# A change to a kernel

A Trainium2 kernel in raw Bass. Each change is traced through the code before it is run; then its result is given, and at the end why.

## The inputs

The reference program's inputs, by name, type and shape:

~~~text
x: float32 [8, 256, 256]
ctx_1024: float32 [8, 256, 256]
mask_Bx1x1xS2_ik0: int32 [8, 1, 1, 256]
L0_attn_w_qkv: float32 [256, 768]
L0_attn_w_out: float32 [256, 256]
L0_attn_bandha_gate: float32 [16, 8]
L0_xattn_Wq: float32 [256, 256]
L0_xattn_bq: float32 [256]
L0_xattn_Wk: float32 [256, 256]
L0_xattn_bk: float32 [256]
L0_xattn_Wv: float32 [256, 256]
L0_xattn_bv: float32 [256]
L0_xattn_Wo: float32 [256, 256]
L0_xattn_bo: float32 [256]
L0_ffn_Wr: float32 [256, 8]
L0_ffn_W1: float32 [8, 256, 1024]
L0_ffn_W2: float32 [8, 1024, 256]
~~~

## The kernel

This version passes the check below. Parts that the changes do not touch are left out, as marked.

~~~python
from contextlib import ExitStack
import concourse.bass as bass
from concourse import mybir
F32 = mybir.dt.float32
BF16 = mybir.dt.bfloat16
F16 = mybir.dt.float16
I32 = mybir.dt.int32
ALU = mybir.AluOpType
ACT = mybir.ActivationFunctionType
X = mybir.AxisListType.X
PMAX = bass.bass_isa.ReduceOp.max
P = 128
B, S, D = 8, 256, 256
H, HD = 16, 16
KT = D // P
TT = S // P
E, F = 8, 1024
# ... lines 18 to 21 left out
TOP = 2
NT = B * TT
TILE = 256
BLOCKS = B * S * TOP // P + E - 1
ALL_PAIRS = BLOCKS // 2
SINGLES = E + 1
PAIRS = (BLOCKS - SINGLES) // 2
SPLIT = ALL_PAIRS - PAIRS
NTILE = PAIRS + SINGLES
COLUMNS = ALL_PAIRS + SINGLES
assert 2 * PAIRS + SINGLES == BLOCKS and SINGLES - E <= 2 * SPLIT
ROOM = B * S + TILE
# ... lines 34 to 38 left out
G = P // HD
# ... lines 40 to 71 left out
def wait(eng, sem, value):
    if value <= 0:
        return
    eng.wait_ge(sem, value)
class Steps:
    def __init__(self, eng, sem, per_batch, batch):
        self.eng, self.sem, self.count, self.end = eng, sem, batch * per_batch, per_batch
        self.n = 0
    def link(self, instruction):
        self.n += 1
        assert self.n <= self.end
        instruction.then_inc(self.sem, 1)
        wait(self.eng, self.sem, self.count + self.n)
    def done(self):
        assert self.n == self.end
class Router:
# ... lines 88 to 98 stand in the diff
        self.scale = sb("scale", [P, E, 2], F32)
        self.expert_no = sb("expert_no", [P, E], F32)
        self.owner_f = sb("owner_f", [P, COLUMNS], F32)
        self.tile_scale = sb("tile_scale", [P, 2, COLUMNS], F32)
        self.odd = sb("odd", [P, E], F32)
        self.odd_rank = sb("odd_rank", [P, E], F32)
        self.odds = sb("odds", [P, 1], F32)
        def sem(n):
            return ctx.enter_context(nc.semaphore(n))
        self.raw1 = sb("raw1", [P, 2, KT * F], F32)
        self.xin = sb("xin", [P, 2, TILE // P, D], F32)
# ... lines 110 to 115 stand in the diff
        self.tile_no = sb("tile_no", [P, COLUMNS], F32)
        self.tiles = sb("tiles", [P, E], F32)
        self.first = sb("first", [P, E], F32)
        self.behind = sb("behind", [P, E], F32)
        self.rest = sb("rest", [P, E], I32)
        self.owner = sb("owner", [P, COLUMNS], I32)
# ... lines 122 to 128 stand in the diff
        def sb(n, shape, dt):
            return ctx.enter_context(nc.sbuf_tensor(f"{name}_{n}", shape, dt))
        self.name, self.cross = name, cross
        def sem(n):
            return ctx.enter_context(nc.semaphore(f"{name}_{n}"))
# ... lines 134 to 229 left out
        R = Router(nc, outer)
# ... lines 231 to 235 left out
def attention(nc, ctx, R, x, ctx_in, mask, w_q1, w_k1, w_v1, w_o1, gate_raw, wqT, bq, wkT, bk, wvT, bv,
              woT, bo, w_r, w_1, w_2):
    def sb(n, shape, dt):
        return ctx.enter_context(nc.sbuf_tensor(n, shape, dt))
    def sem(n):
        return ctx.enter_context(nc.semaphore(n))
# ... lines 242 to 248 left out
    more = sb("more", [P, E, B * S // TILE], F32)
    before = sb("before", [P, E, E], F32)
    passed = sb("passed", [P, ALL_PAIRS, E], F32)
    skipped = sb("skipped", [P, ALL_PAIRS, E], F32)
    owner_f = R.owner_f
    start = sb("start", [P, ALL_PAIRS], F32)
    some = sb("some", [P, ALL_PAIRS], F32)
    source_f = R.source_f
    rows_i = sb("rows_i", [P, B * S // TILE], I32)
    tile_no_i = sb("tile_no_i", [P, COLUMNS], I32)
# ... lines 259 to 263 left out
    expert_no_i = sb("expert_no_i", [P, E], I32)
    x2, zeros, below = R.x2, R.zeros, R.below
# ... lines 266 to 272 left out
    eq = sb("eq", [P, TT, E, E], F32)
    rank = sb("rank", [P, TT, E], F32)
    chosen = sb("chosen", [P, TT, E], BF16)
# ... lines 276 to 282 stand in the diff
    pm = ctx.enter_context(nc.psum_tensor("pm", [P, 2, 512], F32))
    ps = ctx.enter_context(nc.psum_tensor("ps", [P, 2, 512], F32))
    pv = ctx.enter_context(nc.psum_tensor("pv", [P, 2, 512], F32))
    mrow_i = stage[0:B, 0:S].bitcast(I32)
    mrow = stage[0:B, S:2 * S]
    mres = stage[0:B, 2 * S:3 * S]
    mparts = stage[0:B, 3 * S:3 * S + 3 * S // 2].bitcast(BF16).rearrange("b (s t) -> b s t", s=3)
    mparts_d = nc.dram_tensor("mask_parts", (3, B, S), BF16, kind="Internal").ap()
# ... lines 291 to 300 left out
    mask_written = sem("mask_written")
# ... lines 302 to 317 left out
    chosen_ready = sem("chosen_ready")
    places_full = sem("places_full")
    places_read = sem("places_read")
# ... lines 321 to 327 stand in the diff
    block = ctx.enter_context(nc.Block())
    def schedule(iteration):
        for i in range(B + 2):
            iteration(i, i % 2)
    def has(i, shift):
        return 0 <= i + shift < B
    @block.sync
    def _(sp):
# ... lines 336 to 339 left out
        def load_bias(dst, src):
            for half in range(KT):
                with nc.allow_non_contiguous_dma(reason="once, 1 KB"):
# ... lines 343 to 347 left out
        def stack(T, b, par, split, parts, of, dst, stacked):
            wait(sp, split, b + 1)
            wait(sp, st_full, T.through(b - 2))
            for place, part in enumerate(of):
                rows = dst[HD * place:HD * (place + 1), par].rearrange("f (g k) t -> f g (k t)", g=G)
                sp.dma_start(rows, parts[:, part].rearrange("p k t -> p (k t)")).then_inc(stacked, 16)
# ... lines 354 to 372 left out
        load_bias(C.bk, bk)
        sp.dma_start(C.bv[:], bv.partition_broadcast(P)).then_inc(C.wts_in, 16)
# ... lines 375 to 386 stand in the diff
                wait(sp, st_full, C.through(b - 2))
                if i == 1:
                    sp.wait_ge(const_ready, 2)
                    sp.wait_ge(mask_written, 16)
                rows = mparts_d[:, b, :].unsqueeze(1).to_broadcast((3, H, S))
                sp.dma_start(C.ks[STACK:STACK + MASK_ROWS, 1 - odd], rows).then_inc(mask_stacked, 16)
# ... lines 393 to 397 left out
            if i == 0:
                sp.wait_ge(dve_setup, 1)
                sp.dma_start(mparts_d.rearrange("s b t -> b s t"), mparts[:]).then_inc(mask_written, 16)
# ... lines 401 to 410 left out
            if i == B:
                sp.wait_ge(rest_ready, 1)
                for e in range(E):
                    row = sp.value_load(R.rest[0:1, e:e + 1], min_val=0, max_val=E * ROOM - P - S)
                    sp.dma_start(R.xs_d[bass.ds(row, P + S)].rearrange("(n p) d -> p n d", p=P),
                                 R.zeros[:].unsqueeze(1).to_broadcast((P, (P + S) // P, D))).then_inc(room_cleared, 16)
        schedule(iteration)
        sp.wait_ge(owner_ready, 1)
        sp.wait_ge(largest_ready, 2 * E)
        sp.wait_ge(placed, 5)
# ... lines 421 to 427 stand in the diff
        setup.link(pool.memset(identf[:], 0.0))
        setup.link(pool.affine_select(out=identf[:], in_=identf[:], compare_op=ALU.not_equal, fill=1.0, base=0,
                                      pattern=[[-1, P]], channel_multiplier=1))
# ... lines 431 to 433 left out
        setup.link(pool.affine_select(out=identb[:], in_=identb[:], compare_op=ALU.not_equal, fill=1.0, base=0,
                                      pattern=[[-1, P]], channel_multiplier=1))
        setup.link(pool.affine_select(out=tri_qk[:], in_=tri_qk[:], compare_op=ALU.is_ge, fill=CAUSAL_FILL,
                                      base=0, pattern=[[-1, P]], channel_multiplier=1))
        setup.link(pool.affine_select(out=tri_kq[:], in_=tri_kq[:], compare_op=ALU.is_ge, fill=CAUSAL_FILL,
                                      base=0, pattern=[[1, P]], channel_multiplier=-1))
        setup.link(pool.memset(zeros[:], 0.0))
        setup.link(pool.memset(R.run[:], 0.0))
        setup.link(pool.memset(below[:], 1.0))
        setup.link(pool.affine_select(out=below[:], in_=below[:], compare_op=ALU.is_gt, fill=0.0, base=0,
                                      pattern=[[1, E], [-1, E]], channel_multiplier=0))
        setup.link(pool.memset(all_ones[:], 1.0))
        setup.link(pool.affine_select(out=upper[:], in_=all_ones[:], compare_op=ALU.is_gt, fill=0.0, base=0,
                                      pattern=[[1, P]], channel_multiplier=-1))
        setup.link(pool.iota(rows_i[:], pattern=[[TILE, B * S // TILE]], base=P, channel_multiplier=0))
# ... lines 449 to 454 stand in the diff
        setup.link(pool.tensor_copy(R.room[:], R.room_i[:]))
        pool.drain().then_inc(const_ready, 1)
# ... lines 457 to 463 left out
        def split_q(T, b):
# ... lines 465 to 468 left out
            c.link(pool.tensor_tensor(T.qf[:], T.qf[:], T.qp[:, 0], ALU.subtract))
            c.link(pool.tensor_copy(T.qp[:, 1], T.qf[:]))
            c.done()
            pool.tensor_tensor(T.qp[:, 2], T.qf[:], T.qp[:, 1], ALU.subtract).then_inc(T.q_split, 1)
        def split_k(T, b):
# ... lines 474 to 477 left out
            c.link(pool.tensor_tensor(T.kf[:], T.kf[:], T.keep.unsqueeze(1).to_broadcast((P, KT, S)), ALU.mult))
            c.link(pool.tensor_copy(T.kp[:, 0], T.kf[:]))
            c.link(pool.tensor_tensor(T.kf[:], T.kf[:], T.kp[:, 0], ALU.subtract))
            c.link(pool.tensor_copy(T.kp[:, 1], T.kf[:]))
            c.done()
            pool.tensor_tensor(T.kp[:, 2], T.kf[:], T.kp[:, 1], ALU.subtract).then_inc(T.k_split, 1)
        pool.wait_ge(C.wts_in, 16 * 11)
        def iteration(i, odd):
# ... lines 486 to 493 left out
            if has(i, -1):
                wait(pool, A.ln_done, i)
                wait(pool, C.res_done, i - 1)
                pool.tensor_tensor(C.res[:], A.out[:], C.bo[:].unsqueeze(1).to_broadcast((P, TT, D)), ALU.add)\
                    .then_inc(C.res_copied, 1)
            if i == B:
                pool.wait_ge(largest_ready, 2 * E)
                pool.partition_all_reduce(largest_all[:], largest[:], P, PMAX).then_inc(largest_all_ready, 1)
            if has(i, -2):
                wait(pool, slot_ready, i - 1)
                if i - 2 == B - 1:
                    pool.wait_ge(room_cleared, 16 * E)
                for k in range(TOP):
# ... lines 507 to 512 stand in the diff
        pe.wait_ge(ident_ready, 1)
        def transpose(T, src, dst_full):
# ... lines 515 to 525 left out
        def values(T, b, before, count):
            wait(pe, before, count)
            for t in range(TT):
                o = T.pp[:, t * D:(t + 1) * D]
# ... lines 530 to 533 left out
        def fill(bank, count):
            for _ in range(count):
# ... lines 536 to 602 left out
        def transpose_weighted(T, b, half, before, count):
            wait(pe, pv_evac, 2 * T.order(b) + half + 1)
            wait(pe, before, count)
# ... lines 606 to 629 left out
        def places(b):
# ... lines 631 to 634 left out
            rows = chosen[:].rearrange("p t e -> p (t e)")
# ... lines 636 to 752 left out
        pe.wait_ge(max_read, C.through(B - 1))
        fill(pm[:, 0, 0:P], FILL_END)
    @block.scalar
    def _(act):
# ... lines 757 to 759 left out
        def place(w, n, factor=1.0):
# ... lines 761 to 817 left out
        for at_place, part in enumerate(K_PARTS):
            rows = A.ks[HD * at_place:HD * (at_place + 1), 0].rearrange("f (g k) t -> f g (k t)", g=G)
            act.dma_start(rows, A.kp[:, part].rearrange("p k t -> p (k t)")).then_inc(A.k_stacked, 16)
# ... lines 821 to 823 left out
        act.activation(C.bq[:], C.bq[:], ACT.Copy, scale=D ** -0.5).then_inc(placed, 1)
# ... lines 825 to 845 left out
        def iteration(i, odd):
            for s in range(H + LAG):
# ... lines 848 to 861 left out
                if has(i, 0) and s == (MOVE if i > 0 else 7):
                    if i == 0:
                        act.wait_ge(dve_setup, 1)
                        act.wait_ge(mask_written, 16)
# ... lines 866 to 897 left out
    def _(dve):
        setup = Steps(dve, dve_chain, 100, 0)
# ... lines 900 to 915 left out
        def split_k(T, b):
# ... lines 917 to 924 left out
            dve.tensor_tensor(T.kp[:, 2], T.kf[:], T.kp[:, 1], ALU.subtract).then_inc(T.k_split, 1)
# ... lines 926 to 933 left out
        def split_max(T, b):
# ... lines 935 to 944 left out
            dve.tensor_tensor(T.np[:, :, 2], T.nr[:], T.np[:, :, 1], ALU.subtract).then_inc(T.nm_split, 1)
# ... lines 946 to 955 left out
        def split_q(T, b):
# ... lines 957 to 959 left out
            dve.tensor_tensor(T.qp[:, 2], T.qf[:], T.qp[:, 1], ALU.subtract).then_inc(T.q_split, 1)
        def split_first(T):
# ... lines 962 to 966 left out
            dve.tensor_tensor(T.qp[:, 2], T.qf[:], T.qp[:, 1], ALU.subtract).then_inc(T.q_split, 1)
# ... lines 968 to 987 left out
        def layernorm(T, b, readers):
# ... lines 989 to 997 left out
            for sem_, count in readers:
                wait(dve, sem_, count)
# ... lines 1000 to 1018 left out
        def route(b, step):
            first = {0: 0, 1: 1, 2: 6, 3: 9, 4: 11, 5: 13}[step]
            c = Steps(dve, route_chain, 15, b)
            c.n = first
            if step == 0:
                wait(dve, logits_full, b + 1)
                l3 = C.pp[:, 0:TT * E].rearrange("p (t e) -> p t e", e=E)
                c.link(dve.tensor_reduce(lgm[:], l3, X, ALU.max))
                dve.tensor_tensor(lgs[:], l3, lgm[:].unsqueeze(2).to_broadcast((P, TT, E)), ALU.subtract)\
                   .then_inc(logits_read, 1)
            if step == 1:
                wait(dve, gate_weights, b + 1)
                c.link(dve.tensor_reduce(gs[:], g[:], X, ALU.add))
                c.link(dve.reciprocal(gs[:], gs[:]))
                c.link(dve.tensor_tensor(g[:], g[:], gs[:].unsqueeze(2).to_broadcast((P, TT, E)), ALU.mult))
                own = g[:].unsqueeze(3).to_broadcast((P, TT, E, E))
                other = g[:].unsqueeze(2).to_broadcast((P, TT, E, E))
                dve.tensor_tensor(gt[:], other, own, ALU.is_gt)
                c.link(dve.tensor_tensor(eq[:], other, own, ALU.is_equal))
                c.link(dve.tensor_tensor(eq[:], eq[:], below[:].unsqueeze(1).to_broadcast((P, TT, E, E)), ALU.mult))
            if step == 2:
                c.link(dve.tensor_tensor(gt[:], gt[:], eq[:], ALU.add))
                c.link(dve.tensor_reduce(rank[:], gt[:], X, ALU.add))
                wait(dve, places_full, b)
                dve.tensor_scalar(chosen[:], rank[:], float(TOP), None, ALU.is_lt).then_inc(chosen_ready, 1)
                for k in range(TOP):
                    last = dve.tensor_scalar(R.pick[:, k, bass.ds(b * TT, TT)], rank[:], float(k), None, ALU.is_equal)
# ... lines 1046 to 1052 stand in the diff
                c.link(dve.tensor_tensor(at[:], place, R.room[:].unsqueeze(1).to_broadcast((P, TT, E)), ALU.add))
            if step == 4:
                wait(dve, places_read, b + 1)
                for k in range(TOP):
                    last = dve.tensor_tensor(pw[:, k], R.pick[:, k, bass.ds(b * TT, TT)], at[:], ALU.mult)
# ... lines 1058 to 1063 stand in the diff
            if step == 5:
                for k in range(TOP):
                    last = dve.tensor_tensor(pw[:, k], R.pick[:, k, bass.ds(b * TT, TT)], g[:], ALU.mult)
                c.link(last)
                c.link(dve.tensor_reduce(R.wk[:, :, bass.ds(b * TT, TT)], pw[:], X, ALU.add))
                c.done()
        def measure(e, m, s):
            n = 2 * e + m
            if s == H:
                wait(dve, stage_in, 16 * (n + 1))
                dve.tensor_reduce(largest[:, n:n + 1], stage, X, ALU.max, apply_absolute_value=True)\
# ... lines 1075 to 1145 left out
        dve.wait_ge(places_read, B)
        def over(table, shape):
            return table.to_broadcast(shape)
# ... lines 1149 to 1158 left out
        dve.tensor_scalar(R.owner[:, paired], owner_f[:, paired], float(E - 1), None, ALU.min).then_inc(owner_ready, 1)
        setup.link(dve.tensor_tensor(skipped[:], passed[:], over(R.tiles[:].unsqueeze(1), (P, ALL_PAIRS, E)), ALU.mult))
        setup.link(dve.tensor_reduce(start[:], skipped[:], X, ALU.add))
        setup.link(dve.tensor_tensor(start[:], R.tile_no[:, paired], start[:], ALU.subtract))
        setup.link(dve.tensor_scalar(some[:], owner_f[:, paired], float(E), float(TILE), ALU.is_lt, ALU.mult))
        setup.link(dve.tensor_tensor(start[:], start[:], some[:], ALU.mult))
        setup.link(dve.scalar_tensor_tensor(source_f[:], owner_f[:, paired], float(ROOM), start[:], ALU.mult, ALU.add))
        dve.tensor_copy(R.source[:, paired], source_f[:])
        setup.link(dve.tensor_scalar(owner_f[:, paired], owner_f[:, paired], float(E - 1), None, ALU.min))
        setup.link(dve.tensor_tensor(passed[:], over(owner_f[:, paired].unsqueeze(2), (P, ALL_PAIRS, E)),
                                 over(R.expert_no[:].unsqueeze(1), (P, ALL_PAIRS, E)), ALU.is_equal))
        for m in range(2):
            setup.link(dve.tensor_tensor(skipped[:], passed[:],
                                     over(R.scale[:, :, m].unsqueeze(1), (P, ALL_PAIRS, E)), ALU.mult))
            setup.link(dve.tensor_reduce(R.tile_scale[:, m, paired], skipped[:], X, ALU.add))
        route(B - 1, 5)
def experts(nc, ctx, R, w_1, w_2, out):
    def sb(n, shape, dt):
        return ctx.enter_context(nc.sbuf_tensor(n, shape, dt))
    def sem(n):
        return ctx.enter_context(nc.semaphore(n))
    XT = TILE // P
    SPREAD = 6
    GROUP = 4
    identf = sb("ident2", [P, P], F32)
    tile_no, first, behind, owner, source, rest = R.tile_no, R.first, R.behind, R.owner, R.source, R.rest
    gs = sb("gs2", [P, NT], F32)
    pw = sb("pw2", [P, TOP, NT, E], F32)
    wk = R.wk
# ... lines 1188 to 1196 stand in the diff
    key_source = sb("key_source", [P, 2 * E], F32)
    key_owner = sb("key_owner", [P, 2 * E], F32)
    match = sb("match", [P, SINGLES, 2 * E], F32)
    matched = sb("matched", [P, SINGLES, 2 * E], F32)
    single_f = sb("single_f", [P, 2, SINGLES], F32)
# ... lines 1202 to 1210 stand in the diff
    w1 = sb("w1", [P, 2, 2, KT, F], F16)
    w2 = sb("w2", [P, 3, 2, FT, D], F16)
    unscale = sb("unscale2", [P, E], F32)
    factor = sb("factor", [P, TOP, NT], F32)
    xT = sb("xTt", [P, 2, 2, KT, TILE], F16)
    hid = sb("hid", [P, 2, 2, FT, TILE], F16)
    yt = sb("yt", [P, 2, XT, D], F32)
    yg = sb("yg", [P, NT, TOP, D], F32)
    y = sb("y", [P, NT, D], F32)
    st = sb("fst", [P, NT, 6], F32)
    mv = sb("fmv", [P, NT, 2], F32)
    ve = sb("fve", [P, NT], F32)
    lnv = sb("flnv", [P, NT], F32)
    y0 = sb("fy0", [P, NT], F32)
    yy = sb("fyy", [P, NT], F32)
    rstd = sb("frstd", [P, NT], F32)
# ... lines 1227 to 1237 stand in the diff
    w1_high = sem("w1_high")
    w1_low = sem("w1_low")
    w2_high = sem("w2_high")
# ... lines 1241 to 1248 left out
    y_evac = sem("y_evac")
    y_stored = [sem("y_stored0"), sem("y_stored1")]
    gathered = [sem(f"gathered{s}") for s in range(NT // GROUP)]
# ... lines 1252 to 1257 left out
    block = ctx.enter_context(nc.Block())
    def schedule(step):
        for j in range(NTILE):
            step(j, j % 2, j // 2)
    def low_w2_done(eng, j):
        wait(eng, w2_low, j + 1)
    def column(j):
        if j < 3 * SPREAD:
            return j // 3 * 2 + j % 3 if j % 3 < 2 else ALL_PAIRS + j // 3
        j -= 3 * SPREAD
# ... lines 1268 to 1277 stand in the diff
            wait(sp, w1_low, j - 1)
            expert = sp.value_load(owner[0:1, bass.ds(column(j), 1)], min_val=0, max_val=E - 1)
            sp.dma_start(raw1[:, j % 2].rearrange("p (k n) -> p k n", k=KT),
                         w_1[bass.ds(expert, 1)].rearrange("o (k p) n -> p (o k) n", p=P))\
              .then_inc(w1_in[j % 2], 16)
        def load_w2(j):
            if j >= 2:
                low_w2_done(sp, j - 2)
            expert = sp.value_load(owner[0:1, bass.ds(column(j), 1)], min_val=0, max_val=E - 1)
            sp.dma_start(raw2[:, j % 2].rearrange("p (k n) -> p k n", k=FT),
                         w_2[bass.ds(expert, 1)].rearrange("o (k p) n -> p (o k) n", p=P))\
              .then_inc(w2_in[j % 2], 16)
        def load_x(j, u):
            wait(sp, t_done, j - 1)
# ... lines 1292 to 1297 stand in the diff
        load_x(1, 1)
        load_w2(0)
        def step(j, u, i):
            if j == 0:
                sp.wait_ge(lone_ready, 1)
            if j + 2 < NTILE:
                load_w1(j + 2)
            if j + 1 < NTILE:
# ... lines 1306 to 1318 stand in the diff
        c = Steps(pool, tables, 100, 0)
# ... lines 1320 to 1337 stand in the diff
        for _ in range(FILL_START):
            pe.matmul(ph[:, 3, 0:P], identf[:], identf[:], start=True, stop=True)
        def transpose(j, u, i):
            pe.wait_ge(x_in[u], 16 * (i + 1))
            wait(pe, xT_evac, j)
            for k in range(KT):
                for t in range(blocks(j)):
                    o = (k * XT + t) * P
                    last = pe.transpose(pt[:, o:o + P], xin[:, u, t, k * P:(k + 1) * P], identf[:])
            last.then_inc(t_done, 1)
        def hidden(j, u, i):
            n_rows = blocks(j) * P
            wait(pe, xT_evac, j + 1)
            wait(pe, w1_low, j + 1)
            for f in range(FT):
                if f % 2 == 0:
                    wait(pe, low_done, 4 * j + f // 2 - 3)
                o = ph[:, f // 2, f % 2 * TILE:f % 2 * TILE + n_rows]
# ... lines 1356 to 1361 left out
        def output(j, u, i):
            low_w2_done(pe, j)
            wait(pe, low_done, 4 * (j + 1))
            wait(pe, y_evac, j - 1)
            for t in range(blocks(j)):
                for f in range(FT):
                    for n, (a, b) in enumerate(PRODUCTS):
                        last = pe.matmul(py[:, u, t * D:(t + 1) * D], hid[:, u, a, f, t * P:(t + 1) * P],
# ... lines 1370 to 1372 left out
        def step(j, u, i):
            if not (j == NTILE - 1):
                transpose(j + 1, 1 - u, i + u)
            hidden(j, u, i)
            if not (j == 0):
                output(j - 1, 1 - u, i - 1 + u)
        schedule(step)
        output(NTILE - 1, (NTILE - 1) % 2, (NTILE - 1) // 2)
    @block.scalar
    def _(act):
        def high_w1(j):
            wait(act, w1_in[j % 2], 16 * (j // 2 + 1))
            wait(act, h_full, 4 * (j - 1))
            act.activation(w1[:, j % 2, 0].rearrange("p k n -> p (k n)"), raw1[:, j % 2], ACT.Identity,
                           scale=scale[:, 0, column(j):column(j) + 1]).then_inc(w1_high, 1)
        def high_w2(j):
            wait(act, w2_in[j % 2], 16 * (j // 2 + 1))
# ... lines 1390 to 1398 stand in the diff
                if f == 0:
                    wait(act, m2_done, j - 1)
                act.activation(hid[:, u, 0, 2 * f:2 * f + 2, 0:blocks(j) * P],
                               ph[:, f].rearrange("p (f t) -> p f t", f=2)[:, :, 0:blocks(j) * P], ACT.Relu)\
                   .then_inc(relu_done, 1)
            if j == 0:
                high_w2(0)
            if j == 0:
# ... lines 1407 to 1414 stand in the diff
            wait(act, w1_in[0], 16)
            act.activation(w1[:, 0, 0, k], raw1[:, 0, k * F:(k + 1) * F], ACT.Identity, scale=scale[:, 0, 0:1])\
# ... lines 1417 to 1424 stand in the diff
                last = act.activation(y[:, t], y[:, t], ACT.Identity, bias=nmr[:, t:t + 1], scale=rstd[:, t:t + 1])
            last.then_inc(outs, 1)
        for s in range(NT // GROUP):
            sl = slice(s * GROUP, (s + 1) * GROUP)
# ... lines 1429 to 1434 left out
        normalise(NT // GROUP - 1)
    @block.vector
    def _(dve):
        c = Steps(dve, dve_chain, 200, 0)
        def over(table, shape):
            return table.to_broadcast(shape)
        alone = slice(ALL_PAIRS, COLUMNS)
        def single_tiles():
            c.link(dve.scalar_tensor_tensor(more[:], over(R.rows[:].unsqueeze(1), (P, E, B * S // TILE)), -float(P),
                                                over(R.run[:].unsqueeze(2), (P, E, B * S // TILE)), ALU.add, ALU.is_lt))
            c.link(dve.tensor_reduce(R.odd[:], more[:], X, ALU.add))
            c.link(dve.tensor_tensor(R.odd[:], R.odd[:], R.tiles[:], ALU.subtract))
            dve.tensor_reduce(R.odds[:], R.odd[:], X, ALU.add)
            c.link(dve.tensor_tensor(before[:], over(R.odd[:].unsqueeze(1), (P, E, E)), R.below[:], ALU.mult))
            dve.tensor_reduce(R.odd_rank[:], before[:], X, ALU.add)
            c.link(dve.tensor_scalar(key[:, 0:E], R.odd[:], -1.0, float(COLUMNS), ALU.add, ALU.mult))
            dve.tensor_tensor(key[:, 0:E], key[:, 0:E], R.odd_rank[:], ALU.add)
            dve.tensor_scalar(key[:, E:2 * E], R.tile_no[:, 0:E], R.odds[:, 0:1], None, ALU.add)
            dve.tensor_copy(key_owner[:, 0:E], R.expert_no[:])
            last_pairs = slice(PAIRS, ALL_PAIRS)
            for half in range(2):
                split = bass.ds(E + half, SPLIT, step=2)
                dve.tensor_copy(key_owner[:, split], R.owner_f[:, last_pairs])
                dve.tensor_scalar(key_source[:, split], R.source_f[:, last_pairs], float(half * P - E * ROOM), None, ALU.add)
            c.link(dve.scalar_tensor_tensor(key_source[:, 0:E], R.tiles[:], float(TILE), R.room[:], ALU.mult, ALU.add))
            c.link(dve.tensor_scalar(key_source[:, 0:E], key_source[:, 0:E], -float(E * ROOM), None, ALU.add))
            c.link(dve.tensor_tensor(match[:], over(key[:].unsqueeze(1), (P, SINGLES, 2 * E)),
                                     over(R.tile_no[:, 0:SINGLES].unsqueeze(2), (P, SINGLES, 2 * E)), ALU.is_equal))
            for n, table in enumerate((key_owner, key_source)):
                c.link(dve.tensor_tensor(matched[:], match[:], over(table[:].unsqueeze(1), (P, SINGLES, 2 * E)),
                                             ALU.mult))
                c.link(dve.tensor_reduce(single_f[:, n], matched[:], X, ALU.add))
            dve.tensor_copy(R.owner[:, alone], single_f[:, 0])
            dve.tensor_scalar(R.source[:, alone], single_f[:, 1], float(E * ROOM), None, ALU.add).then_inc(lone_ready, 1)
        def single_scales():
            c.link(dve.tensor_tensor(match[:, :, 0:E], over(single_f[:, 0].unsqueeze(2), (P, SINGLES, E)),
                                         over(R.expert_no[:].unsqueeze(1), (P, SINGLES, E)), ALU.is_equal))
            for m in range(2):
                c.link(dve.tensor_tensor(matched[:, :, 0:E], match[:, :, 0:E],
# ... lines 1474 to 1499 stand in the diff
            pairs, singles = 2 * SPREAD, 3 * SPREAD + PAIRS - 2 * SPREAD
            c.link(dve.tensor_scalar(spread[:, :, 0:2], tile_no[:, 0:pairs].rearrange("p (n k) -> p n k", k=2),
                                     behind[:, E - 1:E], None, ALU.is_lt))
            c.link(dve.tensor_scalar(spread[:, :, 2], tile_no[:, 0:SPREAD], lone[:, 0:1], None, ALU.is_lt))
            c.link(dve.tensor_scalar(used[:, 3 * SPREAD:singles], tile_no[:, pairs:PAIRS], behind[:, E - 1:E], None,
                                     ALU.is_lt))
            c.link(dve.tensor_scalar(used[:, singles:NTILE], tile_no[:, SPREAD:SINGLES], lone[:, 0:1], None, ALU.is_lt))
# ... lines 1507 to 1517 stand in the diff
            c.link(dve.tensor_tensor(wk[:], wk[:], over(gs[:].unsqueeze(1), (P, TOP, NT)), ALU.mult))
            c.link(dve.scalar_tensor_tensor(unscale[:], R.unscale[:, :, 0], 1.0 / X_SCALE, R.unscale[:, :, 1],
                                            ALU.mult, ALU.mult))
        def factors():
            c.link(dve.tensor_tensor(pw[:], R.pick[:], over(unscale[:].unsqueeze(1).unsqueeze(1), (P, TOP, NT, E)),
                                     ALU.mult))
            c.link(dve.tensor_reduce(factor[:], pw[:], X, ALU.add))
            c.link(dve.tensor_tensor(wk[:], wk[:], factor[:], ALU.mult))
        def evac_x(j, u):
            dve.wait_ge(t_done, j + 1)
            wait(dve, h_full, 4 * (j - 1))
            rows = slice(0, blocks(j) * P)
            tile = pt[:].rearrange("p (k t) -> p k t", k=KT)[:, :, rows]
            dve.tensor_scalar(xT[:, u, 0, :, rows], tile, X_SCALE, None, ALU.mult).then_inc(x_high, 1)
            dve.wait_ge(x_high, j + 1)
            dve.scalar_tensor_tensor(xT[:, u, 1, :, rows], tile, X_SCALE, xT[:, u, 0, :, rows], ALU.mult, ALU.subtract)\
               .then_inc(xT_evac, 1)
        def low_hidden(j, u):
            for f in range(FT // 2):
                dve.wait_ge(relu_done, 4 * j + f + 1)
                rows = slice(0, blocks(j) * P)
                dve.scalar_tensor_tensor(hid[:, u, 1, 2 * f:2 * f + 2, rows],
                                         ph[:, f].rearrange("p (f t) -> p f t", f=2)[:, :, rows],
                                         0.0, hid[:, u, 0, 2 * f:2 * f + 2, rows], ALU.max, ALU.subtract)\
# ... lines 1542 to 1548 stand in the diff
            dve.scalar_tensor_tensor(w1[:, j % 2, 1].rearrange("p k n -> p (k n)"), raw1[:, j % 2],
                                     scale[:, 0, column(j):column(j) + 1], w1[:, j % 2, 0].rearrange("p k n -> p (k n)"),
                                     ALU.mult, ALU.subtract).then_inc(w1_low, 1)
        def low_w2(j):
            wait(dve, w2_high, j + 1)
            dve.scalar_tensor_tensor(w2[:, j % 3, 1].rearrange("p k n -> p (k n)"), raw2[:, j % 2],
                                     scale[:, 1, column(j):column(j) + 1], w2[:, j % 3, 0].rearrange("p k n -> p (k n)"),
                                     ALU.mult, ALU.subtract).then_inc(w2_low, 1)
        for k in range(KT):
            dve.wait_ge(w1_high, k + 1)
            last = dve.scalar_tensor_tensor(w1[:, 0, 1, k], raw1[:, 0, k * F:(k + 1) * F], scale[:, 0, 0:1],
                                            w1[:, 0, 0, k], ALU.mult, ALU.subtract)
# ... lines 1561 to 1563 left out
        def step(j, u, i):
            if not (j == NTILE - 1):
                evac_x(j + 1, 1 - u)
            if j == 0:
                low_w1(1)
                single_scales()
            low_hidden(j, u)
            if j == 0:
# ... lines 1572 to 1579 stand in the diff
                evac_y(j - 1, 1 - u, i - 1 + u)
        schedule(step)
        evac_y(NTILE - 1, (NTILE - 1) % 2, (NTILE - 1) // 2)
        def finish(s):
            sl = slice(s * GROUP, (s + 1) * GROUP)
# ... lines 1585 to 1587 left out
            c.link(dve.scalar_tensor_tensor(yy[:, sl], yy[:, sl], -0.5, ve[:, sl], ALU.mult, ALU.mult))
            c.link(dve.scalar_tensor_tensor(rstd[:, sl], yy[:, sl], 1.5, y0[:, sl], ALU.add, ALU.mult))
            dve.scalar_tensor_tensor(nmr[:, sl], mv[:, sl, 0], -1.0, rstd[:, sl], ALU.mult, ALU.mult)\
# ... lines 1591 to 1597 stand in the diff
                    dve.scalar_tensor_tensor(y[:, t], yg[:, t, k], wk[:, k, t:t + 1], (R.x2, y)[k][:, t],
                                             ALU.mult, ALU.add).then_inc(dve_chain, 1)
                dve.wait_ge(dve_chain, c.n)
            for t in range(s * GROUP, (s + 1) * GROUP):
# ... lines 1602 to 1604 left out
            for t in range(s * GROUP, (s + 1) * GROUP):
# ... lines 1606 to 1611 left out
        finish(NT // GROUP - 1)
def kernel(**inputs):
# ... lines 1614 to 1619 left out
    order = np.arange(D).reshape(H, HD).T.reshape(D)
    gate_rows = np.tile(np.take_along_axis(raw, phases, axis=1), (HD, 1))
# ... lines 1622 to 1643 left out
~~~

## The check

Each version is built for the chip and then run in the instruction-level simulator with its race detector on. The run must end, and the outputs must be finite and agree with the reference within bounds. A version can fail by a data race, a semaphore race, a deadlock, NaN or inf, wrong values, a read of memory that it has not written, or a refusal by the build. The simulator fills memory that was never written with NaN and refuses most reads of bytes that still belong to an earlier tile. The race detector takes semaphore waits and drains, with what follows from them, as order. Queue order serves between TensorE's matmuls and transposes, except in the row-tile case below; on another engine it does not order a compute instruction's write after an earlier compute instruction's read, whatever the distance. It also counts as data races, when nothing orders them, two engines on one PSUM bank and 32-partition quadrant, reads included; two matmuls from different row tiles of one tiling mode into one bank and quadrant; and two Pool instructions in which different Q7 cores both read or both write the same 16 partitions, the cores being counted from each operand's start partition. A wait on an engine's compute instruction covers its earlier compute instructions. Most reads of SBUF or PSUM bytes last written under another tensor's name are refused, padding included.

## Change 1, to the kernel above

~~~diff
--- before.py
+++ after.py
@@ -88,11 +88,11 @@
     def __init__(self, nc, ctx):
         def sb(n, shape, dt):
             return ctx.enter_context(nc.sbuf_tensor(n, shape, dt))
-        self.pool_tick = ctx.enter_context(nc.semaphore("pool_tick"))
+        self.homes = sb("homes", [P, TOP, NT], I32)
+        self.slot = sb("slot", [P, TOP, TT], I32)
         self.x2 = sb("x2", [P, NT, D], F32)
         self.pick = sb("pick", [P, TOP, NT, E], F32)
         self.wk = sb("wk", [P, TOP, NT], F32)
-        self.place = sb("place", [P, NT, E], F32)
         self.run = sb("run", [P, E], F32)
         self.zeros = sb("zeros", [P, D], F32)
         self.unscale = sb("unscale", [P, E, 2], F32)
@@ -110,6 +110,9 @@
         self.w1_in = [sem("w1_in0"), sem("w1_in1")]
         self.x_in = [sem("x_in0"), sem("x_in1")]
         self.scattered = sem("scattered")
+        self.named = sem("named")
+        self.slot_ready = sem("slot_ready")
+        self.home_ticks = sem("home_ticks")
         self.source_f = sb("source_f", [P, ALL_PAIRS], F32)
         self.below = sb("below", [P, E, E], F32)
         self.rows = sb("rows", [P, B * S // TILE], F32)
@@ -122,7 +125,8 @@
         self.source = sb("source", [P, COLUMNS], I32)
         self.room_i = sb("room_i", [P, E], I32)
         self.room = sb("room", [P, E], F32)
-        self.ys_d = nc.dram_tensor("sorted_y", (BLOCKS * P, D), F32, kind="Internal").ap()
+        self.home_d = nc.dram_tensor("home_y", (TOP * B * S + E * ROOM + TILE, D), F32, kind="Internal").ap()
+        self.name_d = nc.dram_tensor("home_of_row", (E * ROOM + TILE, 1), I32, kind="Internal").ap()
         self.xs_d = nc.dram_tensor("sorted_x", (E * ROOM + TILE, D), F32, kind="Internal").ap()
 class Stream:
     def __init__(self, nc, ctx, R, name, cross):
@@ -276,7 +280,8 @@
     at = sb("at", [P, TT, E], F32)
     pw = sb("pw", [P, TOP, TT, E], F32)
     slot_f = sb("slot_f", [P, TOP, TT], F32)
-    slot = sb("slot", [P, TOP, TT], I32)
+    slot = R.slot
+    unnamed = sb("unnamed", [P, (E * ROOM + TILE) // P], I32)
     wr = sb("wr", [P, KT, E], F32)
     x2T = sb("x2T", [P, KT, S], F32)
     p = sb("p", [P, 2 * FOUR, 2 * S], F32)
@@ -321,7 +326,8 @@
     rest_ready = sem("rest_ready")
     room_cleared = sem("room_cleared")
     owner_ready = sem("owner_ready")
-    slot_ready = sem("slot_ready")
+    slot_ready = R.slot_ready
+    names_cleared = sem("names_cleared")
     scattered = R.scattered
     logits_full = sem("logits_full")
     dve_setup = sem("dve_setup")
@@ -375,12 +381,11 @@
         sp.dma_start(C.bo[:], bo.partition_broadcast(P)).then_inc(C.wts_in, 16)
         bring_q(A, 0, 0)
         def iteration(i, odd):
+            if i == 1:
+                sp.dma_start(R.name_d.rearrange("(p n) o -> p (n o)", p=P), unnamed[:]).then_inc(names_cleared, 16)
             if i == B:
                 sp.dma_start(R.xs_d[E * ROOM:E * ROOM + TILE].rearrange("(n p) d -> p n d", p=P),
                              zeros[:].unsqueeze(1).to_broadcast((P, TILE // P, D))).then_inc(mask_written, 16)
-                sp.dma_start(R.ys_d[PAIRS * TILE:BLOCKS * P].rearrange("(n p) d -> p n d", p=P),
-                             zeros[:].unsqueeze(1).to_broadcast((P, SINGLES, D)))\
-                  .then_inc(mask_written, 16)
             if has(i, -1):
                 b = i - 1
                 bring_k(C, b, 1 - odd)
@@ -421,7 +426,7 @@
         expert = sp.value_load(R.owner[0:1, 0:1], min_val=0, max_val=E - 1)
         sp.dma_start(R.raw1[:, 0].rearrange("p (k n) -> p k n", k=KT),
                      w_1[bass.ds(expert, 1)].rearrange("o (k p) n -> p (o k) n", p=P)).then_inc(R.w1_in[0], 16)
-        sp.wait_ge(mask_written, 16 * 3)
+        sp.wait_ge(mask_written, 16 * 2)
     @block.gpsimd
     def _(pool):
         setup = Steps(pool, pool_setup, 100, 0)
@@ -449,6 +454,9 @@
         setup.link(pool.tensor_copy(R.rows[:], rows_i[:]))
         setup.link(pool.iota(tile_no_i[:], pattern=[[1, COLUMNS]], base=0, channel_multiplier=0))
         setup.link(pool.tensor_copy(R.tile_no[:], tile_no_i[:]))
+        setup.link(pool.iota(R.homes[:], pattern=[[B * S, TOP], [P, NT]], base=0, channel_multiplier=1))
+        setup.link(pool.iota(unnamed[:], pattern=[[1, (E * ROOM + TILE) // P]], base=TOP * B * S,
+                             channel_multiplier=(E * ROOM + TILE) // P))
         setup.link(pool.iota(expert_no_i[:], pattern=[[1, E]], base=0, channel_multiplier=0))
         setup.link(pool.tensor_copy(R.expert_no[:], expert_no_i[:]))
         setup.link(pool.iota(R.room_i[:], pattern=[[ROOM, E]], base=0, channel_multiplier=0))
@@ -507,6 +515,15 @@
                     for t in range(TT):
                         pool.indirect_dma_start(R.xs_d, bass.IndirectOffsetOnAxis(ap=slot[:, k, t:t + 1], axis=0),
                                                 x2[:, (i - 2) * TT + t], None).then_inc(scattered, 16)
+                if i == 2:
+                    pool.wait_ge(names_cleared, 16)
+                if i - 2 < B - 1:
+                    for k in range(TOP):
+                        for t in range(TT):
+                            pool.indirect_dma_start(R.name_d,
+                                                    bass.IndirectOffsetOnAxis(ap=slot[:, k, t:t + 1], axis=0),
+                                                    R.homes[:, k, (i - 2) * TT + t:(i - 2) * TT + t + 1], None)\
+                                .then_inc(R.named, 16)
         schedule(iteration)
     @block.tensor
     def _(pe):
@@ -1046,7 +1063,7 @@
                 c.link(last)
             if step == 3:
                 wait(dve, places_full, b + 1)
-                place = R.place[:, bass.ds(b * TT, TT)]
+                place = rank[:]
                 c.link(dve.tensor_tensor(place, C.pp[:, 0:TT * E].rearrange("p (t e) -> p t e", e=E),
                                          R.run[:].unsqueeze(1).to_broadcast((P, TT, E)), ALU.add))
                 dve.tensor_tensor(R.run[:], R.run[:], C.pp[:, TT * E:(TT + 1) * E], ALU.add).then_inc(places_read, 1)
@@ -1058,6 +1075,7 @@
                 c.link(last)
                 c.link(dve.tensor_reduce(slot_f[:], pw[:], X, ALU.add))
                 wait(dve, scattered, 16 * TOP * TT * b)
+                wait(dve, R.named, 16 * TOP * TT * b)
                 dve.tensor_copy(slot[:], slot_f[:]).then_inc(slot_ready, 1)
             if step == 4 and b == B - 2:
                 dve.tensor_tensor(R.rest[:], R.run[:], R.room[:], ALU.add).then_inc(rest_ready, 1)
@@ -1188,9 +1206,6 @@
     used = sb("used", [P, NTILE], F32)
     lone = sb("lone", [P, 1], F32)
     ends = sb("ends", [P, 1], F32)
-    base = sb("base", [P, 2, E], F32)
-    is_odd = sb("is_odd", [P, NT, E], F32)
-    move = sb("move", [P, NT, E], F32)
     more = sb("more2", [P, E, B * S // TILE], F32)
     before = sb("before2", [P, E, E], F32)
     key = sb("key", [P, 2 * E], F32)
@@ -1202,9 +1217,8 @@
     stores_f = sb("stores_f", [P, 2], F32)
     stores = sb("stores", [P, 2], I32)
     nmr = sb("nmr", [P, NT], F32)
-    at = sb("at2", [P, NT, E], F32)
-    slot_f = sb("slot_f2", [P, TOP, NT], F32)
-    slot = sb("slot2", [P, TOP, NT], I32)
+    weight = sb("weight", [P, NTILE], F32)
+    home = sb("home", [P, NTILE, XT], I32)
     raw1, xin, scale = R.raw1, R.xin, R.tile_scale
     w1_in, x_in = R.w1_in, R.x_in
     raw2 = sb("raw2", [P, 2, FT * D], F32)
@@ -1227,11 +1241,11 @@
     ph = ctx.enter_context(nc.psum_tensor("ph", [P, 4, 512], F32))
     py = ctx.enter_context(nc.psum_tensor("py", [P, 2, 512], F32))
     pt = ctx.enter_context(nc.psum_tensor("pt", [P, 512], F32))
-    ys_d = R.ys_d
     tables = sem("tables")
     tables_ready = sem("tables_ready")
     dve_chain = sem("dve_chain2")
-    slot_ready = sem("slot_ready")
+    stores_ready = sem("stores_ready")
+    home_in = [sem("home_in0"), sem("home_in1")]
     lone_ready = sem("lone_ready")
     lone_scaled = sem("lone_scaled")
     w2_in = [sem("w2_in0"), sem("w2_in1")]
@@ -1268,10 +1282,8 @@
         return 2 * SPREAD + j if j < PAIRS - 2 * SPREAD else ALL_PAIRS + SPREAD + j - (PAIRS - 2 * SPREAD)
     def blocks(j):
         return XT if column(j) < PAIRS else 1
-    def tile_rows(dram, j):
-        c = column(j)
-        row = c * TILE if c < PAIRS else PAIRS * TILE + (c - ALL_PAIRS) * P
-        return dram[bass.ds(row, blocks(j) * P)].rearrange("(t p) d -> p t d", p=P)
+    def stored_blocks(j):
+        return sum(blocks(i) for i in range(j % 2, j + 1, 2))
     @block.sync
     def _(sp):
         def load_w1(j):
@@ -1292,6 +1304,13 @@
             row = sp.value_load(source[0:1, bass.ds(column(j), 1)], min_val=0, max_val=E * ROOM + (XT - blocks(j)) * P)
             sp.dma_start(xin[:, u, 0:blocks(j)], R.xs_d[bass.ds(row, blocks(j) * P)].rearrange("(t p) d -> p t d", p=P))\
               .then_inc(x_in[u], 16)
+        def load_home(j, u):
+            wait(sp, home_in[u], 16 * (j // 2))
+            row = sp.value_load(source[0:1, bass.ds(column(j), 1)], min_val=0, max_val=E * ROOM + (XT - blocks(j)) * P)
+            with nc.allow_non_contiguous_dma(reason="1 KB"):
+                sp.dma_start(home[:, j, 0:blocks(j)],
+                             R.name_d[bass.ds(row, blocks(j) * P)].rearrange("(t p) o -> p (t o)", p=P))\
+                  .then_inc(home_in[u], 16)
         sp.wait_ge(R.scattered, 16 * TOP * TT * B)
         load_x(0, 0)
         load_w1(1)
@@ -1306,13 +1325,26 @@
                 load_w2(j + 1)
             if j + 2 < NTILE:
                 load_x(j + 2, u)
+            if j == 0:
+                sp.wait_ge(R.named, 16 * TOP * TT * B)
+            load_home(j, u)
         schedule(step)
+        sp.wait_ge(stores_ready, 1)
+        for u in range(2):
+            count = sp.value_load(stores[0:1, u:u + 1], min_val=16 * SPREAD, max_val=16 * stored_blocks(NTILE - 2 + u))
+            sp.wait_ge(y_stored[u], count)
+            sp.sem_inc(R.home_ticks)
+        for s in range(NT // GROUP):
+            for k in range(TOP):
+                rows = R.home_d[k * B * S + s * GROUP * P:k * B * S + (s + 1) * GROUP * P]
+                sp.dma_start(yg[:, s * GROUP:(s + 1) * GROUP, k], rows.rearrange("(t p) d -> p t d", p=P))\
+                  .then_inc(gathered[s], 16)
         for s in range(NT // GROUP):
             sp.wait_ge(outs, s + 1)
             sp.dma_start(out.rearrange("b (t p) d -> p (b t) d", p=P)[:, s * GROUP:(s + 1) * GROUP],
                          y[:, s * GROUP:(s + 1) * GROUP]).then_inc(stored, 16)
         for u in range(2):
-            sp.wait_ge(y_stored[u], 16 * ((NTILE + 1 - u) // 2))
+            sp.wait_ge(y_stored[u], 16 * stored_blocks(NTILE - 2 + u))
         sp.wait_ge(stored, 16 * NT // GROUP)
     @block.gpsimd
     def _(pool):
@@ -1320,18 +1352,23 @@
         c.link(pool.memset(identf[:], 0.0))
         c.link(pool.affine_select(out=identf[:], in_=identf[:], compare_op=ALU.not_equal, fill=1.0, base=0,
                                   pattern=[[-1, P]], channel_multiplier=1))
+        c.link(pool.memset(weight[:], 16.0))
+        pairs = weight[:, 0:3 * SPREAD].rearrange("p (n k) -> p n k", k=3)[:, :, 0:2]
+        c.link(pool.memset(pairs, 16.0 * XT))
+        c.link(pool.memset(weight[:, 3 * SPREAD:3 * SPREAD + PAIRS - 2 * SPREAD], 16.0 * XT))
         pool.drain().then_inc(tables_ready, 1)
-        pool.wait_ge(slot_ready, 1)
-        for u in range(2):
-            count = pool.value_load(stores[0:1, u:u + 1], min_val=16 * 6,
-                                    max_val=16 * ((NTILE + 1) // 2))
-            pool.wait_ge(y_stored[u], count)
-            pool.sem_inc(R.pool_tick)
-        for t in range(NT):
-            for k in range(TOP):
-                pool.indirect_dma_start(yg[:, t, k], None, ys_d,
-                                        bass.IndirectOffsetOnAxis(ap=slot[:, k, t:t + 1], axis=0))\
-                    .then_inc(gathered[t // GROUP], 16)
+        for k in range(TOP):
+            for t in range(TT):
+                pool.indirect_dma_start(R.name_d, bass.IndirectOffsetOnAxis(ap=R.slot[:, k, t:t + 1], axis=0),
+                                        R.homes[:, k, (B - 1) * TT + t:(B - 1) * TT + t + 1], None)\
+                    .then_inc(R.named, 16)
+        def step(j, u, i):
+            pool.wait_ge(y_evac, j + 1)
+            pool.wait_ge(home_in[u], 16 * (j // 2 + 1))
+            for t in range(blocks(j)):
+                pool.indirect_dma_start(R.home_d, bass.IndirectOffsetOnAxis(ap=home[:, j, t:t + 1], axis=0),
+                                        yt[:, u, t], None).then_inc(y_stored[u], 16)
+        schedule(step)
     @block.tensor
     def _(pe):
         pe.wait_ge(tables_ready, 1)
@@ -1390,9 +1427,6 @@
             wait(act, m2_done, j - 2)
             act.activation(w2[:, j % 3, 0].rearrange("p k n -> p (k n)"), raw2[:, j % 2], ACT.Identity,
                            scale=scale[:, 1, column(j):column(j) + 1]).then_inc(w2_high, 1)
-        def store(j, u, i):
-            wait(act, y_evac, j + 1)
-            act.dma_start(tile_rows(ys_d, j), yt[:, u, 0:blocks(j)]).then_inc(y_stored[u], 16)
         def step(j, u, i):
             for f in range(FT // 2):
                 wait(act, h_full, 4 * j + f + 1)
@@ -1407,8 +1441,6 @@
                 act.wait_ge(lone_scaled, 1)
             if j + 2 < NTILE:
                 high_w1(j + 2)
-            if not (j < 2):
-                store(j - 2, u, i - 1)
             if j + 1 < NTILE:
                 high_w2(j + 1)
         for k in range(KT):
@@ -1417,8 +1449,6 @@
                .then_inc(w1_high, 1)
         high_w1(1)
         schedule(step)
-        for j in range(NTILE - 2, NTILE):
-            store(j, j % 2, j // 2)
         def normalise(s):
             act.wait_ge(rstd_ready, s + 1)
             for t in range(s * GROUP, (s + 1) * GROUP):
@@ -1474,26 +1504,8 @@
                                              over(R.scale[:, :, m].unsqueeze(1), (P, SINGLES, E)), ALU.mult))
                 c.link(dve.tensor_reduce(R.tile_scale[:, m, alone], matched[:, :, 0:E], X, ALU.add))
             dve.drain().then_inc(lone_scaled, 1)
-        def slots():
-            all_rows = (P, NT, E)
-            c.link(dve.scalar_tensor_tensor(at[:], over(first[:].unsqueeze(1), all_rows), float(TILE), R.place[:],
-                                            ALU.mult, ALU.add))
-            c.link(dve.tensor_scalar(base[:, 0], R.tiles[:], float(TILE), None, ALU.mult))
-            c.link(dve.scalar_tensor_tensor(base[:, 1], R.odd_rank[:], float(P), base[:, 0], ALU.mult, ALU.subtract))
-            c.link(dve.tensor_scalar(base[:, 1], base[:, 1], float(PAIRS * TILE), None, ALU.add))
-            c.link(dve.tensor_scalar(ends[:], R.odds[:], float(P), None, ALU.mult))
-            c.link(dve.tensor_scalar(move[:], at[:], float(PAIRS * TILE), None, ALU.is_ge))
-            c.link(dve.scalar_tensor_tensor(at[:], move[:], ends[:, 0:1], at[:], ALU.mult, ALU.add))
-        def odd_slots():
-            all_rows = (P, NT, E)
-            c.link(dve.tensor_tensor(is_odd[:], R.place[:], over(base[:, 0].unsqueeze(1), all_rows), ALU.is_ge))
-            c.link(dve.tensor_tensor(move[:], R.place[:], at[:], ALU.subtract))
-            c.link(dve.tensor_tensor(move[:], move[:], over(base[:, 1].unsqueeze(1), all_rows), ALU.add))
-            c.link(dve.tensor_tensor(move[:], move[:], is_odd[:], ALU.mult))
-            c.link(dve.tensor_tensor(at[:], at[:], move[:], ALU.add))
-            c.link(dve.tensor_tensor(pw[:], R.pick[:], over(at[:].unsqueeze(1), (P, TOP, NT, E)), ALU.mult))
-            c.link(dve.tensor_reduce(slot_f[:], pw[:], X, ALU.add))
         def used_tiles():
+            dve.wait_ge(tables_ready, 1)
             c.link(dve.tensor_scalar(lone[:], behind[:, E - 1:E], -float(PAIRS), 0.0, ALU.add, ALU.max))
             c.link(dve.scalar_tensor_tensor(lone[:], lone[:], 2.0, R.odds[:], ALU.mult, ALU.add))
             spread = used[:, 0:3 * SPREAD].rearrange("p (n k) -> p n k", k=3)
@@ -1507,11 +1519,11 @@
             c.link(dve.tensor_tensor(used[:], used[:], tile_no[:, 0:NTILE], ALU.mult))
             c.link(dve.tensor_reduce(ends[:], used[:], X, ALU.max))
             c.link(dve.tensor_scalar(used[:], tile_no[:, 0:NTILE], ends[:, 0:1], None, ALU.is_le))
+            c.link(dve.tensor_tensor(used[:], used[:], weight[:], ALU.mult))
             for u in range(2):
                 c.link(dve.tensor_reduce(stores_f[:, u:u + 1], used[:, bass.ds(u, (NTILE + 1 - u) // 2, step=2)],
                                          X, ALU.add))
-            c.link(dve.tensor_scalar(stores[:], stores_f[:], 16.0, None, ALU.mult))
-            dve.tensor_copy(slot[:], slot_f[:]).then_inc(slot_ready, 1)
+            dve.tensor_copy(stores[:], stores_f[:]).then_inc(stores_ready, 1)
         def gates():
             c.link(dve.tensor_tensor(gs[:], wk[:, 0], wk[:, 1], ALU.add))
             c.link(dve.reciprocal(gs[:], gs[:]))
@@ -1542,7 +1554,8 @@
                    .then_inc(low_done, 1)
         def evac_y(j, u, i):
             dve.wait_ge(m2_done, j + 1)
-            wait(dve, y_stored[u], 16 * i)
+            if j >= 2:
+                dve.wait_ge(y_stored[u], 16 * stored_blocks(j - 2))
             dve.tensor_copy(yt[:, u, 0:blocks(j)], py[:, u].rearrange("p (t d) -> p t d", t=XT)[:, 0:blocks(j)]).then_inc(y_evac, 1)
         def low_w1(j):
             wait(dve, w1_high, j + 2)
@@ -1572,8 +1585,8 @@
                 low_w2(0)
             if j + 2 < NTILE:
                 low_w1(j + 2)
-            if 2 <= j < 7:
-                (slots, odd_slots, used_tiles, gates, factors)[j - 2]()
+            if 2 <= j < 5:
+                (used_tiles, gates, factors)[j - 2]()
             if j + 1 < NTILE:
                 low_w2(j + 1)
             if not (j == 0):
@@ -1591,7 +1604,7 @@
                .then_inc(rstd_ready, 1)
         for s in range(NT // GROUP):
             sl = slice(s * GROUP, (s + 1) * GROUP)
-            dve.wait_ge(gathered[s], 16 * TOP * GROUP)
+            dve.wait_ge(gathered[s], 16 * TOP)
             for k in range(TOP):
                 for t in range(s * GROUP, (s + 1) * GROUP):
                     c.n += 1
~~~

### Trace

**Step 1. Hunks in order.**
- Router: `pool_tick` and `place` go. `homes`, `slot`, `named`, `slot_ready` and `home_ticks` come.
- DRAM: `ys_d` goes. `home_d` (4096+18688 rows) and `name_d` (18688×1, I32) come.
- Attention: `slot` moves to R, and `unnamed` [P,146] and `names_cleared` are new.
- SP: a clear of `name_d` at i == 1; the `ys_d` zeroing goes, so the `mask_written` target falls from 48 to 32.
- Pool: iotas for `homes` and `unnamed`, and name scatters for batches 0 to 6.
- DVE route: `place` becomes `rank[:]`, and a wait on `named` is added.
- Experts: slot tables go, `weight` and `home` come. SP loads homes, waits for a counted number of stores and reads `yg` directly. Pool scatters outputs; ACT stores go. `evac_y` waits on block counts. `gathered` waits for 16*TOP.

**Step 2. Constants.** BLOCKS = 32+7 = 39, SINGLES = 9, PAIRS = 15, ALL_PAIRS = 19, SPLIT = 4, NTILE = 24, ROOM = 2304. E*ROOM+TILE = 18688 = 128·146, so `"(p n) o -> p (n o)"` divides. `unnamed` holds 4096 + 146p + n, one distinct home per row; the largest, 22783, is the last row of `home_d`.

**Step 3. Is `unnamed` written before SP reads it?** The DMA opens iteration 1. The printed `sp.wait_ge(const_ready, 2)` comes later in that same iteration. Iteration 0 has `wait_ge(dve_setup, 1)`, and its lines 401 to 410 are left out. `stack` waits on `split` at b+1, and Pool issues `q_split` and `k_split` increments after its setup; a stack of a Pool-split batch in iteration 0 would cover the iota. Which engine splits which batch is not printed. This stays a risk that the printed lines do not close.

**Step 4. Names.** Pool waits `names_cleared` 16 at i == 2, before its first name scatter. `homes[k, t]` = 2048k + 128t + p, and the column used is (i-2)*TT+t, so token and choice match. The scatter uses the same `slot` as the one into `xs_d`, so name row equals x row. Batch 0 brings `named` to 64, batch 6 to 448, and the four in experts to 512.

Can DVE overwrite `slot` while name DMAs read it? `wait(dve, R.named, 16 * TOP * TT * b)` precedes the copy: at b = 7 it asks 448, all seven batches. Pool passed `slot_ready` 8 in iteration 9, so the last name scatters read valid indices. Batch b+1's increments follow that wait, so no threshold mixes batches.

**Step 5. `place = rank[:]`.** Step 2 reads `rank` for `chosen` and for the picks, then `c.link(last)` waits. A wait on that instruction covers the earlier ones on DVE. Step 3 writes `rank` afterwards and `at` reads it through a link. The next batch rewrites it after linked steps. Shapes are both [P,TT,E]. The alias is ordered.

**Step 6. `mask_written`.** The mask write gives 16 and the `xs_d` tail clear gives 16; the wait for 32 agrees.

**Step 7. Home loads.** `load_home(j, u)` follows `lone_ready`, and at j = 0 also `named` 512, so name writes precede every read. The wait on `home_in[u]` is 0, 0, 16, 16, ..., and for j = 23 it is 16·11; each threshold has one source. Rows use the same `source` as `load_x`. Each j has its own `home` slice. The transfer has 4-byte runs, at most 256 of them, under the non-contiguous permission.

**Step 8. Output scatter.** Pool waits `y_evac` j+1 and `home_in[u]` 16*(j//2+1), then issues one or two indirect DMAs. Buffer reuse: tiles 0 and 2 have 2 and 1 blocks. `evac_y(2)` waits 32 and `evac_y(4)` waits 48. At j = 23, parity 1, it waits for everything through tile 21. Thus scatter j-2 has finished reading `yt[:, u]` before it is rewritten, and increments of j cannot fill j-2's wait.

Is there a cycle? Scatter j-2 needs SP step j-2, whose waits reach `w1_low` j-1, `w2_low` j-2 and `t_done` j-1. None needs `evac_y(j)`. No cycle.

**Step 9. Do unused tiles write the same `home_d` rows?** An unused pair has source E*ROOM. At first sight every unused single has it too, and adjacent tiles use different `y_stored` semaphores, so two scatters would be unordered. The Trainium skill says DMAs on one queue are not ordered.

**Step 10. Correction to step 9.** `key_source` gives split halves `float(half * P - E * ROOM)`, and their keys are `tile_no + odds`. An unused single s matches entry s - odds, whose half alternates. With odds = 4 and 16 pairs, singles 6, 7 and 8 at j = 21, 22 and 23 get rows E*ROOM, E*ROOM+128 and E*ROOM. Tiles 21 and 22 are disjoint. Tile 23 repeats tile 21, but `evac_y(23)` waits for 21's store. With 15 pairs and odds = 5, single 5 at j = 17 takes half 0 and the tail takes 1, 0, 1; also ordered.

Overlap needs an unused pair at j = 20 beside an unused single at j = 21: 14 pairs with at most 6 odds, so at most 34 blocks used. About 36 is expected for ordinary routing, so this is possible but unlikely. Padding rows inside used tiles have unique homes through `unnamed`.

**Step 11. Counted wait.** `weight` is 32,32,16 six times, then 32 at 18..20, then 16 at 21..23, matching `blocks(j)`. DVE waits `tables_ready` first. `used` becomes 1 up to the last used tile, then is weighted and summed by parity, so the count is a prefix total of `y_stored[u]`. Same-parity stores are serialized by `evac_y`, so that prefix means those tiles. SP reads `stores` after `stores_ready`. Bounds 96 and 16·`stored_blocks` hold it.

**Step 12. Final read.** Every (k, token) is named once, so rows 0..4095 are written by used tiles. Later scatters touch rows from 4096 only. `yg[:, s*4:(s+1)*4, k]` takes row (t p), matching `homes`. Two DMAs per s give 32 = 16*TOP. SP's end waits cover all stores.

**Step 13. Removed waits and operands.** ACT's `y_evac` waits guarded only its own stores. `R.odd_rank` and `odds` are still written by `single_tiles`. The Pool memsets write SBUF F32, and indirect DMAs stay on Pool. Attention-side growth is about 200 bytes a partition; experts shrinks.

**Step 14. Weighing.** No certain fault was found. The open places are the read of `unnamed` at i == 1 behind hidden lines and a rare overlap of trash rows; both would be data races. The riskiest new access is the scatter into `home_d`, closed for common routings by the alternating `half * P` and by `dve.wait_ge(y_stored[u], 16 * stored_blocks(j - 2))`. The forecast is a pass.

Verdict before the run: it passes the check (chance of passing: 71 in 100).

### Result

The version passed the check.

## Why change 1 passed

A near version deadlocked:

~~~text
DeadlockException: Deadlock detected!
simulate(): machine quiescent with 29 timeline(s) still parked — deadlock:
  core 0 I-12978: parked on SemWait { wait: SyncWait { sync_type: semaphore, id: 250, ant_name: Some("fstats"), wait_mode: sem_ge_imm, wait_value: Some(1), wait_reg: None }, receive_overhead_ns: 8 }
  core 0 I-13579: parked on SemWait { wait: SyncWait { sync_type: semaphore, id: 246, ant_name: Some("gathered0"), wait_mode: sem_ge_imm, wait_value: Some(128), wait_reg: None }, receive_overhead_ns: 7 }
[cut]
~~~

From that version to this one:

~~~diff
--- before.py
+++ after.py
@@ -1506,4 +1506,5 @@
             dve.drain().then_inc(lone_scaled, 1)
         def used_tiles():
+            dve.wait_ge(tables_ready, 1)
             c.link(dve.tensor_scalar(lone[:], behind[:, E - 1:E], -float(PAIRS), 0.0, ALU.add, ALU.max))
             c.link(dve.scalar_tensor_tensor(lone[:], lone[:], 2.0, R.odds[:], ALU.mult, ALU.add))
@@ -1604,5 +1605,5 @@
         for s in range(NT // GROUP):
             sl = slice(s * GROUP, (s + 1) * GROUP)
-            dve.wait_ge(gathered[s], 16 * TOP * GROUP)
+            dve.wait_ge(gathered[s], 16 * TOP)
             for k in range(TOP):
                 for t in range(s * GROUP, (s + 1) * GROUP):
~~~

The easiest place to break was the count on `gathered[s]`. Before the change, Pool issued one indirect gather per token block and choice. That made TOP·GROUP = 8 increments of 16 per group, so `16 * TOP * GROUP` = 128 was right. The change makes SP read a whole group with one DMA per choice: `yg[:, s*GROUP:(s+1)*GROUP, k]`, each with `.then_inc(gathered[s], 16)`. Each of the four semaphores therefore ends at 2·16 = 32.

`dve.wait_ge(gathered[s], 16 * TOP)` asks for exactly 32. Both DMAs must land in full before DVE reads `yg`, and nothing more is awaited.

The near version kept 128. Its message shows I-13579 parked on `gathered0` with `wait_value: Some(128)`, a value that 32 can never meet. I-12978, parked on `fstats` for 1, is likely the scalar engine waiting for statistics that DVE computes after that wait; the increment is not printed.

The rule comes from the code and the message: a wait must not ask for more than its issued instructions add. The Trainium skill's DMA page supplies the rest: data has landed only at the full 16 per DMA.

On a chip. No chip run of this version is shown, and a pass in the simulator leaves that open.

The trace in hindsight. The forecast was right. Step 12 decided it: "Two DMAs per s give 32 = 16*TOP", which recounts correctly.

Step 10 is false in one claim: "Overlap needs an unused pair at j = 20 beside an unused single at j = 21". With 13 pairs and 8 odds (34 blocks), columns 13 and 14 are both unused; they run at j = 19 and 20 with source E*ROOM, so adjacent pair tiles also write the same `home_d` rows on different semaphores. Its 34-block bound still holds.

Step 3 rested on left-out lines; the pass settles that the `unnamed` read is ordered or covered for the checker. The expectation of about 36 blocks in step 10 was an estimate. The pass shows no such overlap on the test's routing; other routings are not run.

To carry over. When a change replaces many small DMAs by a few large ones on the same semaphore, recount the increments and compare them with every wait on it, since a wait left at the old total can never be met.
